# A change to a kernel

A Trainium2 kernel in raw Bass. Each change is traced through the code before it is run; then its result is given, and at the end why.

## The inputs

The reference program's inputs, by name, type and shape:

~~~text
x: float32 [4, 512, 128]
ctx_1024: float32 [4, 32, 128]
mask_BxSxS2_bf1: bool [4, 512, 32]
mask_BxS2_bf1: bool [4, 32]
mask_BxS2_ff1: float32 [4, 32]
L0_xattn_qkv_w: float32 [384, 128]
L0_xattn_qkv_b: float32 [384]
L0_xattn_sa_out_w: float32 [128, 128]
L0_xattn_sa_out_b: float32 [128]
L0_xattn_in_proj_w: float32 [384, 128]
L0_xattn_in_proj_b: float32 [384]
L0_xattn_mha_out_w: float32 [128, 128]
L0_xattn_mha_out_b: float32 [128]
L0_xattn_lin1_w: float32 [512, 128]
L0_xattn_lin1_b: float32 [512]
L0_xattn_lin2_w: float32 [128, 512]
L0_xattn_lin2_b: float32 [128]
L0_xattn_ln1_g: float32 [128]
L0_xattn_ln1_b: float32 [128]
L0_xattn_ln2_g: float32 [128]
L0_xattn_ln2_b: float32 [128]
L0_xattn_ln3_g: float32 [128]
L0_xattn_ln3_b: float32 [128]
L0_ffn_w_switch: float32 [128, 8]
L0_ffn_b_switch: float32 [8]
L0_ffn_w1: float32 [8, 128, 512]
L0_ffn_b1: float32 [8, 512]
L0_ffn_w2: float32 [8, 512, 128]
L0_ffn_b2: float32 [8, 128]
L1_xattn_Wq: float32 [128, 128]
L1_xattn_Wkv: float32 [128, 256]
L1_xattn_Wo: float32 [128, 128]
L1_ffn_slot_query: float32 [1, 16, 128]
L1_ffn_d_Wq: float32 [128, 128]
L1_ffn_d_Wk: float32 [128, 128]
L1_ffn_d_Wv: float32 [128, 128]
L1_ffn_d_Wo: float32 [128, 128]
L1_ffn_d_bq: float32 [128]
L1_ffn_d_bk: float32 [128]
L1_ffn_d_bv: float32 [128]
L1_ffn_d_bo: float32 [128]
L1_ffn_c_Wq: float32 [128, 128]
L1_ffn_c_Wk: float32 [128, 128]
L1_ffn_c_Wv: float32 [128, 128]
L1_ffn_c_Wo: float32 [128, 128]
L1_ffn_c_bq: float32 [128]
L1_ffn_c_bk: float32 [128]
L1_ffn_c_bv: float32 [128]
L1_ffn_c_bo: float32 [128]
L1_ffn_e_ln_g: float32 [16, 128]
L1_ffn_e_ln_b: float32 [16, 128]
L1_ffn_e_W1: float32 [16, 128, 512]
L1_ffn_e_b1: float32 [16, 512]
L1_ffn_e_Wg: float32 [16, 128, 512]
L1_ffn_e_bg: float32 [16, 512]
L1_ffn_e_W2: float32 [16, 512, 128]
L1_ffn_e_b2: float32 [16, 128]
L2_xattn_Wq: float32 [64, 128]
L2_xattn_Wk: float32 [64, 128]
L2_xattn_Wv: float32 [64, 128]
L2_xattn_Wout: float32 [128, 64]
L2_ffn_w_g: float32 [128, 8]
L2_ffn_c_fc: float32 [8, 128, 512]
L2_ffn_c_proj: float32 [8, 512, 128]
L3_xattn_wq: float32 [128, 128]
L3_xattn_bq: float32 [128]
L3_xattn_wk: float32 [128, 128]
L3_xattn_bk: float32 [128]
L3_xattn_wv: float32 [128, 128]
L3_xattn_bv: float32 [128]
L3_xattn_wo: float32 [128, 128]
L3_xattn_bo: float32 [128]
L3_ffn_router_w: float32 [8, 128]
L3_ffn_w1: float32 [8, 128, 256]
L3_ffn_b1: float32 [8, 256]
L3_ffn_w2: float32 [8, 256, 128]
L3_ffn_b2: float32 [8, 128]
~~~

## The kernel

This version passes the check below. Parts that the changes do not touch are left out, as marked.

~~~python
from contextlib import ExitStack
import numpy as np
import concourse.bass as bass
from concourse import mybir
ALU = mybir.AluOpType
ACT = mybir.ActivationFunctionType
AX = mybir.AxisListType
F32 = mybir.dt.float32
BF16 = mybir.dt.bfloat16
F32R = mybir.dt.float32r
U8 = mybir.dt.uint8
U32 = mybir.dt.uint32
P = 128
B = 4
S = 512
D = 128
NK = 32
C = S // P
E = 8
# ... lines 20 to 27 left out
ATT = {
# ... lines 29 to 45 left out
def attention(n):
    a = ATT[n]
    return ([("score", n, u) for u in range(a["nu"])] + [("maxima", n)]
            + [("prob", n, g) for g in range(0, a["G"], a["at_once"])] + [("mix", n), ("turn", "mix" + n, D, None, None)])
# ... lines 50 to 64 left out
SEQ2 = [("project", "CBq"), *attention("CB"), ("out", "CBo"),
        ("stats", "out", "x"), ("scale", "xn"), ("turn", "xn", D, None, None), *folded("L2"),
        ("stats", "out2", "x"), ("scale", "xs"), ("turn", "xs", D, None, None), ("router", "wr2"),
        ("choose", "m2"), ("count", "m2"), ("place", "m2")]
SEQ3 = [("sum",), ("stats", "m2", "x"), ("scale", "xn"), ("turn", "xn", D, None, "L3"), ("project", "L3q"), *attention("L3"),
# ... lines 70 to 75 stand in the diff
BUSY_RETURN = 40
EB_IN = 16 * (B + 2)
SENT = 16 * (2 * B * C + 2)
# ... lines 79 to 84 left out
MIX_TURN = {q[3:]: i for i, q in enumerate(ALL_TURNS) if q.startswith("mix")}
def tiles_of(k):
    return BY_TOKEN[ALL_TURNS[k][3:]] if ALL_TURNS[k].startswith("mix") else tuple(range(B))
# ... lines 88 to 171 left out
def build(nc, ins, out):
    ctx = ExitStack()
    with ctx:
# ... lines 175 to 179 left out
        def sem(name):
            return ctx.enter_context(nc.semaphore(name))
        x = sb("x", [P, B * C, D])
        r_ = sb("r", [P, B * C * (D + 1)])
# ... lines 184 to 188 left out
        xT = sb("xT", [P, B, S])
        qTR = under("qTR", [P, B, S])
        qT = sb("qT", [P, B, S])
        bigR = under("bigR", [P, 4, B, S])
        rank_hot = under("rank_hot", [P, B * C, P], BF16)
        big = sb("big", [P, 4, B, S])
# ... lines 195 to 207 left out
        moe_r = under("moe_r", [P, E, 1024])
        moe_w = sb("moe_w", [P, E, 1024])
        RING = 5
        SLOT_BUFS = 12
        ring_r = under("ring_r", [P, RING, 3 * 512])
# ... lines 213 to 218 left out
        kvR = under("kvR", [P, B, ATT["L3"]["R"]])
# ... lines 220 to 233 left out
        KR["L3"] = kvR
# ... lines 235 to 239 left out
        rz = sb("rz", [P, S])
        ring_flat = ring[:, :, :].rearrange("p a b -> p (a b)")
        w3 = moe_w[:, 0:E // 2, :].rearrange("p a (c n) -> p (a c) n", c=2)
        w1_high = {"m2": ring_r[:, :, :].rearrange("p a b -> p (a b)")[:, 0:E * 512].rearrange("p (e n) -> p e n", e=E),
# ... lines 244 to 249 stand in the diff
        rep = sb("rep", [P, B, P])
        vr = sb("vr", [P, B, D])
        st = sb("st", [P, B * C, 6])
# ... lines 253 to 258 left out
        kf_t = xT[:, 0, 0:2 * B * NK]
# ... lines 260 to 276 left out
        gate = sb("gate", [P, B * C, E])
# ... lines 278 to 283 left out
        rank = sb("rank", [P, B * C])
        dest_f = sb("dest_f", [P, 2, 5])
        dest = sb("dest", [P, 2 * E * 5], U32)
# ... lines 287 to 292 stand in the diff
        dm = sb("dm", [P, B, 2])
        dsum = sb("dsum", [P, B, 2])
# ... lines 295 to 301 left out
        flat = big[:, :, :, :].rearrange("p a b n -> p (a b n)")
# ... lines 303 to 310 left out
        xg_high = bigR[:, :, :, :].rearrange("p a b n -> p (a b n)")[:, 1290:2570].rearrange("p (g n) -> p g n", g=2)
# ... lines 312 to 315 left out
        ysb = qT[:, :, :].rearrange("p a b -> p (a b)")[:, 0:1280].rearrange("p (g n) -> p g n", g=2)
        row_d = nc.dram_tensor("row0", (B * S, D), F32, kind="Internal").ap()
# ... lines 318 to 323 stand in the diff
        ld_w2 = sem("ld_w2")
        ld_c = sem("ld_c")
# ... lines 326 to 342 left out
        ld_x = tile_sems("ld_x")
        back = tile_sems("back")
# ... lines 345 to 352 left out
        s_mm, s_max = tile_sems("s_mm"), tile_sems("s_max")
        m_turned, mT_ready = sem("m_turned"), sem("mT_ready")
# ... lines 355 to 361 stand in the diff
        dq_mm, qblk_ready, dv_mm, dv_sb, da_mm, att_ready = (
            sem(n) for n in ("dq_mm", "qblk_ready", "dv_mm", "dv_sb", "da_mm", "att_ready"))
        dmax, dnorm, dp_mm, dp_sb = (tile_sems(n) for n in ("dmax", "dnorm", "dp_mm", "dp_sb"))
        nm_ready, tok_act = sem("nm_ready"), sem("tok_act")
        kb_ready, kr_ready, b3_in, split = sem("kb_ready"), sem("kr_ready"), sem("b3_in"), sem("split")
        x_high, x_low, low_ready = sem("x_high"), sem("x_low"), sem("low_ready")
        x3_dve, x3_gain = sem("x3_dve"), sem("x3_gain")
# ... lines 369 to 374 stand in the diff
            lo, hi = COL_AT[name]
            return col[:, lo + i:lo + i + (n or 1)]
# ... lines 377 to 380 left out
        ident = K("ident")
        def bc(ap, shape, axes):
            for i in axes:
                ap = ap.unsqueeze(i)
            return ap.to_broadcast(shape)
        units0 = {"m0": 0, "whole": 4 * E, "m2": 4 * E + C * B}
        done0 = {"m0": 0, "whole": E, "m2": E + B}
        cols = lambda c: slice(P * c, P * c + P)
# ... lines 389 to 407 left out
        PLACED = {"m0": dict(cap=CAP0, eg=2, ranks=1, whole=0), "m2": dict(cap=CAP2, eg=1, ranks=2, whole=1)}
        for a in PLACED.values():
            a["nb"] = a["cap"] // P
            a["n"] = E - a["whole"]
            a["steps"] = a["cap"] // P
            a["groups"] = a["n"] // a["eg"]
# ... lines 414 to 419 stand in the diff
            return big[:, 2:4, t, :].rearrange("p g (c n) -> p g c n", c=C)[:, :, c, :]
        def moe_load(sp, name, w, F, done):
# ... lines 422 to 427 left out
        def diagonal(j):
            if j < 24:
                return ring_flat[:, E * 512 + B * D + P * j:E * 512 + B * D + P * (j + 1)]
            return kr_w[:, S + P * (j - 24):S + P * (j - 23)] if j < 28 else rz[:, P * (j - 28):P * (j - 27)]
        def stores(name, experts):
            before = 0 if name == "m0" else 16 * PLACED["m0"]["nb"] * E // 2
            return before + 16 * PLACED[name]["nb"] * experts
        @block.sync
        def _(sp):
            for t in range(B):
                sp.dma_start(x[:, C * t:C * t + C, :], ins["x"][t].rearrange("(c p) d -> p c d", p=P)).then_inc(ld_x[t], 16)
            sp.dma_start(row[:, 0:ROW_1], ins["row"][:, 0:ROW_1].to_broadcast([P, ROW_1])).then_inc(ld_r0, 16)
            sp.dma_start(sq[:, SQ_AT["L0q"][0]:SQ_AT["L0o"][1]], ins["sq"][:, SQ_AT["L0q"][0]:SQ_AT["L0o"][1]]).then_inc(ld_w, 16)
            sp.dma_start(row[:, ROW_1:], ins["row"][:, ROW_1:].to_broadcast([P, ROW_N - ROW_1])).then_inc(ld_r, 16)
# ... lines 442 to 453 left out
            sp.dma_start(mask2[:, :, :], ins["mask2"].to_broadcast([P, B * NK]).rearrange("p (b k) -> p b k", b=B)).then_inc(ld_s, 16)
            sp.dma_start(mask3[:, :, :], ins["mask3"].to_broadcast([P, B * NK]).rearrange("p (b k) -> p b k", b=B)).then_inc(ld_s, 16)
# ... lines 456 to 470 left out
            def rows_away():
                for t in range(B):
                    sp.wait_ge(tok_ready, 4 * ROW_TURN + t + 1)
                    sp.wait_ge(tok_act, 4 * ROW_SCALE + t + 1)
                    sp.dma_start(row_d[t * S:(t + 1) * S, :].rearrange("(c p) d -> p c d", p=P), xn[:, C * t:C * t + C, :]).then_inc(rows_eb_out, 16)
            def placed_traffic(name, k):
# ... lines 477 to 480 left out
                for g in range(a["groups"] if name == "m2" else 0):
                    if g >= 2:
                        sp.wait_ge(gT_s, g0 + g - 1)
                    rows = slice((a["whole"] + g) * a["gb"] * P, (a["whole"] + g + 1) * a["gb"] * P)
                    sp.dma_start(xg[:, g % 2, 0:a["gb"] * (D + 1)].rearrange("p (b d) -> p b d", d=D + 1),
                                 tok_d[name][rows, :].rearrange("(p b) d -> p b d", p=P)).then_inc(g_ld[g % 2], 16)
                for i in range(2):
                    sp.wait_ge(gy_st[i], stores(name, (a["n"] + 1 - i) // 2))
                for t in range(B):
                    if name == "m0":
                        sp.dma_start(yg0[:, C * t:C * t + C, :], res_d[name][t * S:(t + 1) * S, :].rearrange("(c p) d -> p c d", p=P)).then_inc(back[t], 16)
                    else:
                        sp.dma_start(yg[:, t, :, :, :].rearrange("p k c d -> p (k c) d"),
                                     res_d[name][2 * t * S:2 * (t + 1) * S, :].rearrange("(p a) d -> p a d", p=P)).then_inc(back[t], 16)
# ... lines 495 to 500 left out
            sp.wait_ge(att_ready, B)
# ... lines 502 to 505 left out
                slot_load(q)
            sp.wait_ge(ey_use, EY_ALL)
# ... lines 508 to 515 stand in the diff
        def _(pe):
            mm = nc.tensor.matmul
            n = dict(turn=0, proj=0, smax=0, att=0, blk=0, g=0, h=0, normed=0, after_average=0, mix=0)
# ... lines 519 to 522 left out
            def turn(src, width, affine, fold):
                k = n["turn"]
                n["turn"] += 1
                mixes = src.startswith("mix")
# ... lines 527 to 544 left out
            def project(name):
# ... lines 546 to 548 left out
                width = w.shape[1]
                def stage(t):
                    pe.wait_ge(xT_ready, turns(k, t))
                    mm(ps[2 * t + 1][0:width, :], w, xT[:, t, :], start=True, stop=True).then_inc(proj_mm, 1)
                return stage
            def out_tokens(name):
                w = wout[name]
                width = w.shape[0]
# ... lines 557 to 568 left out
            def up(f):
                k, blk = n["turn"] - 1, n["blk"]
                n["blk"] += 1
                def stage(t):
# ... lines 573 to 577 left out
                    mm(ps[2 * t + 1 - f % 2][:, :], W("L0l1")[:, cols(f)], xT[:, t, :], start=True, stop=True).then_inc(blk_mm[t], 1)
# ... lines 579 to 618 left out
            def prob(name, g0):
# ... lines 620 to 623 left out
                rows = PD // a["G"]
# ... lines 625 to 638 left out
            def mix(name):
# ... lines 640 to 646 left out
                def stage(t):
                    pe.wait_ge(kv_ready, KV[name] + 1)
                    pe.wait_ge(blk_sb[t], blk)
                    if t in BY_TOKEN[name]:
                        for c in range(C):
# ... lines 652 to 654 left out
                            if c % 2:
                                last.then_inc((z_mm, av_mm)[c // 2], 1)
# ... lines 657 to 660 left out
                    last.then_inc(z_mm, 1)
# ... lines 662 to 759 left out
            def fuse():
                def stage(t):
                    if t == 0:
# ... lines 763 to 765 left out
                        mm(ps[7][:, D:2 * D], V("L0bv").to_broadcast([P, P]), W("L0so"), start=True, stop=True).then_inc(fuse_mm, 1)
# ... lines 767 to 774 left out
            def sum_fetched():
                def stage(t):
                    pe.wait_ge(back[t], 16 * 2)
# ... lines 778 to 782 left out
            make = dict(sum=sum_fetched, turn=turn, project=project, fuse=fuse, keys=keys, out=out_tokens, up=up, down=down, score=score, maxima=maxima, prob=prob,
                        mix=mix, fscore=fscore, fsoft=fsoft, fout=fout, router=router, values=values, dscore=dscore, dturn=dturn,
# ... lines 785 to 799 left out
            def fold_weights():
# ... lines 801 to 804 left out
                low, high = slice(0, 64), slice(64, P)
# ... lines 806 to 832 left out
            def whole_expert(loaded):
                pe.wait_ge(loaded, 32 * E)
                pe.wait_ge(split, 8)
                def hidden(t):
                    pe.wait_ge(low_ready, t + 1)
                    for f in range(4):
                        if t >= 1:
                            pe.wait_ge(h_act, n["h"] - 3)
# ... lines 841 to 844 left out
                def results(t, units):
                    pe.wait_ge(h_act, units)
# ... lines 847 to 858 left out
            def placed(name, k, loaded, bias, prepares):
# ... lines 860 to 875 left out
                g0, h0 = n["g"], n["h"]
                pe.wait_ge(loaded, 32 * E)
                if name == "m2":
                    pe.wait_ge(split, 8)
# ... lines 880 to 887 left out
                        last = nc.tensor.transpose(ps[b // 4][:, cols(b % 4)], xg[:, g % 2, b * (D + 1):b * (D + 1) + D] if name == "m2" else xg0[:, g * gb + b, :], ident)
                    last.then_inc(gT_m, 1)
                    n["g"] += 1
                def hidden(i, between=None):
# ... lines 892 to 896 left out
                    for f in range(4):
# ... lines 898 to 901 left out
                        for j in range(a["pieces"]):
                            u = n["h"] - h0
                            if u >= 4:
                                pe.wait_ge(h_act, n["h"] - 3)
                            tokens = slice(at + j * N, at + (j + 1) * N)
                            if name == "m2":
                                high, low = w1_high[name][:, e, cols(f)], w1_low[name][:, e, cols(f)]
# ... lines 909 to 918 left out
                def results(i, units, blocks=range(nb)):
                    e = i + a["whole"]
                    pe.wait_ge(h_act, units)
                    for b in blocks:
# ... lines 923 to 929 left out
                        if bias is not None:
                            last = mm(o, ident[0:E, e:e + 1].to_broadcast([E, P]), bias[:, :], start=False, stop=True)
# ... lines 932 to 936 left out
                early = a["n"] - 2 if name == "m2" else a["n"]
# ... lines 938 to 946 left out
            def mix_product(e, t, f, bank):
                product(bank, w1_high["m3"][:, e, cols(f)], w1_low["m3"][:, e, cols(f)], qTR[:, t, :], xnR[:, t, :])
                n["h"] += 1
            mix_units = []
            def first():
                def stage(t):
# ... lines 953 to 959 stand in the diff
                return stage
            make["first"] = first
            def mixture(w, F, loaded, bias):
                FC = F // P
                units = list(mix_units)
                def hidden(i):
                    e, t = divmod(i, B)
                    for f in range(FC):
# ... lines 968 to 984 stand in the diff
                    pe.wait_ge(y_used, 3)
                    nc.tensor.transpose(ps[6][:, 0:P], gate[:, :, :].rearrange("p a b -> p (a b)"), ident).then_inc(gT_mm, 1)
                def bias_rows(tiles):
                    pe.wait_ge(gT_sb, 1)
                    for t in tiles:
                        if t != 1:
                            pe.wait_ge(y_used, (4, 0, 5, 6)[t])
                        mine = slice(C * E * t, C * E * (t + 1))
                        mm(ps[7 - t % 2][:, :], gateT[mine, :], bias[mine, :, :].rearrange("p c d -> p (c d)"),
                           start=True, stop=True).then_inc(gb_mm, 1)
                pe.wait_ge(loaded, 32 * E)
# ... lines 996 to 1002 stand in the diff
                        bias_rows((2, 3))
                    outputs(i)
                    if i == B - 1:
# ... lines 1006 to 1011 stand in the diff
                pe.wait_ge(slot_rows, 1)
                nc.tensor.transpose(ps[1][:, 0:P], hrow, ident).then_inc(slot_mm, 1)
# ... lines 1014 to 1020 left out
                for i in range(2 * SE):
                    k, gated, j = i // 8, i // 4 % 2, i % 4
                    e = 4 * k + j
                    last = mm(ps[3 + gated][quad(j), :], hTm[:, quad(e)], unit(i), start=k == 0, stop=k == QK - 1)
                    if i == 2 * SE - 1:
                        last.then_inc(slot_mm, 1)
                    elif i % 3 == 2:
                        last.then_inc(ey_use, 1)
                pe.wait_ge(slot_rows, 3)
                for f in range(4):
                    last = nc.tensor.transpose(ps[6][:, cols(f)], uu[:, cols(f)], ident)
# ... lines 1032 to 1041 left out
                nc.tensor.transpose(ps[7][:, 0:P], orow[:, :], ident).then_inc(slot_mm, 1)
# ... lines 1043 to 1046 left out
            pe.wait_ge(back[0], 16)
# ... lines 1048 to 1056 left out
        def _(act):
            A = nc.scalar.activation
            n = dict(turn=0, proj=0, blk=0, h=0, moe=0, norm=0, scale=0, smax=0, soft=0)
            def turn(src, width, affine, fold):
                k = n["turn"]
                n["turn"] += 1
                def stage(t):
# ... lines 1064 to 1066 left out
                    if affine:
                        A(xT[:, t, :], ps[2 * t][:, :], ACT.Identity, bias=V("b" + affine), scale=V("g" + affine)).then_inc(xT_ready, 1)
                    elif src == "soft":
                        A(big[:, 0, t, 256:256 + P * width], ps[2 * t][:, 0:P * width], ACT.Identity).then_inc(xT_ready, 1)
                    else:
                        A(xT[:, t, :], ps[2 * t][:, :], ACT.Identity).then_inc(xT_ready, 1)
                        if k == LAST_TURN:
                            A(qTR[:, t, :], ps[2 * t][:, :], ACT.Identity).then_inc(x_high, 1)
                return stage
            def project(name):
# ... lines 1077 to 1079 left out
                def stage(t):
                    act.wait_ge(proj_mm, 4 * k + t + 1)
                    A(qT[:, t, :], ps[2 * t + 1][:, :], ACT.Identity, bias=V(bias) if bias else 0.0).then_inc(proj_ready, 1)
# ... lines 1083 to 1086 left out
            def prob(name, g0):
# ... lines 1088 to 1091 left out
                def stage(t):
# ... lines 1093 to 1095 left out
                    for g in range(g0, g0 + m):
                        act.wait_ge(blk_mm[t], blk + g - g0 + 1)
                        A(big[0:RB, g, t, :], ps[2 * t + 1 - g % 2][0:RB, :], ACT.Exp, bias=bias, scale=a["scale"]).then_inc(blk_sb[t], 1)
                return stage
            def fsoft(name):
                smax, f = n["smax"], n["soft"]
                n["soft"] += 1
                def stage(t):
                    act.wait_ge(s_max[t], smax)
                    A(soft(name, t), soft(name, t), ACT.Exp, scale=ATT[name]["scale"]).then_inc(f_exp, 1)
# ... lines 1106 to 1108 left out
            def up(f):
                blk = n["blk"]
                n["blk"] += 1
                def stage(t):
                    act.wait_ge(blk_mm[t], blk + 1)
                    A(big[:, f, t, :], ps[2 * t + 1 - f % 2][:, :], ACT.Relu, bias=V("L0bl1", f)).then_inc(blk_sb[t], 1)
# ... lines 1115 to 1123 left out
            def dturn(g):
                def stage(t):
                    act.wait_ge(dp_mm[t], g + 1)
                    A(big[:, 2 + g, t, :], ps[2 * t + 1 - g][:, :], ACT.Identity).then_inc(dp_sb[t], 1)
# ... lines 1128 to 1142 left out
            def round_keys(name):
                a = ATT[name]
                act.wait_ge(kb_ready, KV[name] + 1)
                A(KR[name][0:a["PD"], :, :], KB[name][0:a["PD"], :, :], ACT.Identity).then_inc(kr_ready, 1)
# ... lines 1147 to 1153 left out
            def chances():
                act.wait_ge(gate_e, n["moe"] + 1)
                A(ga[:, :, :], ga[:, :, :], ACT.Exp).then_inc(gate_ep, 1)
                n["moe"] += 1
            def whole_high():
                for t in range(B):
                    act.wait_ge(xT_ready, turns(WHOLE_TURN, t))
                    A(qTR[:, t, :], xT[:, t, :], ACT.Identity).then_inc(x_high, 1)
            def whole_expert(fn):
                for t in range(B):
                    if t >= 2:
                        act.wait_ge(gy_mm, done0["whole"] + t - 1)
                    for f in range(4):
                        act.wait_ge(h_mm, n["h"] + 1)
                        A(hid[:, t % 2, f, 0:S], ps[2 + f][:, :], fn).then_inc(h_act, 1)
                        n["h"] += 1
            def placed(name, k, fn, bias):
                a = PLACED[name]
                for i in range(a["n"]):
                    e = i + a["whole"]
                    if name == "m2" and i == 2:
                        round_keys("L3")
                    if i >= 2 or name == "m2":
                        act.wait_ge(gy_mm, done0[name] + (a["steps"] * (i - 1) if i else -1))
                    for f in range(4):
                        for j in range(a["pieces"]):
                            u = n["h"] - units0[name]
                            act.wait_ge(h_mm, n["h"] + 1)
                            A(hid[:, i % 2, f, j * a["N"]:(j + 1) * a["N"]], ps[2 + u % 4][:, 0:a["N"]], fn,
                              bias=V(bias, e * 4 + f) if bias else 0.0).then_inc(h_act, 1)
                            n["h"] += 1
            def mix_unit(e, t, f):
                act.wait_ge(h_mm, n["h"] + 1)
                bank = ps[2 * t + f] if e == 0 else ps[(2 * (e * B + t) + f) % 6]
                A(big[:, 2 * (e % 2) + f, t, :], bank[:, :], ACT.Gelu, bias=V("m3b1", 2 * e + f)).then_inc(h_act, 1)
                n["h"] += 1
            def first():
                def stage(t):
                    for f in range(2):
                        mix_unit(0, t, f)
# ... lines 1194 to 1199 stand in the diff
                        A(gateT, ps[6][:, 0:P], ACT.Identity).then_inc(gT_sb, 1)
                    if i >= AHEAD:
# ... lines 1202 to 1207 stand in the diff
            act.wait_ge(minus_half, 1)
            A(early[:, :], half[:, 0:1], ACT.Identity)
            act.wait_ge(ld_c, 32)
# ... lines 1211 to 1214 left out
            A(eu, uu, ACT.Silu).then_inc(e_silu, 1)
            act.wait_ge(e_h, 2)
            A(eg, gg, ACT.Silu).then_inc(e_silu, 1)
# ... lines 1218 to 1222 left out
            placed("m2", 1, ACT.Gelu, None)
            wavefront(make, SEQ3)
            chances()
            mixture()
        @block.vector
        def _(dve):
            v = nc.vector
            n = dict(chain=0, out=0, smax=0, att=0, lg=0, norm=0, fold=0, two=0, mix=0, soft=0)
            nb = B * C
            def link(i):
                n["chain"] += 1
                i.then_inc(dve_chain, 1)
                dve.wait_ge(dve_chain, n["chain"])
            def chunks(t):
                return slice(C * t, C * t + C)
            def stats(added, dst):
# ... lines 1239 to 1243 left out
                def stage(t):
# ... lines 1245 to 1247 left out
                    if added == "out":
                        dve.wait_ge(out_mm, 4 * out_k + t + 1)
                        bank = ps[2 * t + 1]
# ... lines 1251 to 1269 left out
                    else:
                        dve.wait_ge(ld_x[t], 16)
# ... lines 1272 to 1316 left out
            def fscore(name):
                n["smax"] += 1
                smax, H = n["smax"], ATT[name]["H"]
                def stage(t):
# ... lines 1321 to 1326 left out
                    v.tensor_tensor(soft(name, t), soft(name, t), bc(top, [P, C, H, NK], [3]), ALU.subtract).then_inc(s_max[t], 1)
                return stage
            def fsoft(name):
                f, H = n["soft"], ATT[name]["H"]
                n["soft"] += 1
                def stage(t):
                    dve.wait_ge(f_exp, 4 * f + t + 1)
                    total = rs[:, chunks(t), 0:H]
                    link(v.tensor_reduce(total, soft(name, t), AX.X, ALU.add))
                    link(v.reciprocal(total, total))
                    v.tensor_tensor(soft(name, t), soft(name, t), bc(total, [P, C, H, NK], [3]), ALU.mult).then_inc(tok_ready, 1)
                return stage
            def mix(name):
# ... lines 1340 to 1344 left out
                def by_token(t):
                    if name == "L0":
                        dve.wait_ge(res_ready, 4 * (fold - 1) + t + 1)
                    for j in range(2):
                        dve.wait_ge((z_mm, av_mm)[j], 4 * k + t + 1)
# ... lines 1350 to 1357 left out
                def stage(t):
# ... lines 1359 to 1361 left out
                    dve.wait_ge(z_mm, 4 * k + t + 1)
# ... lines 1363 to 1366 left out
                    v.tensor_tensor(xT[:, t, :], ps[2 * t][:, :], rz[:, :], ALU.mult).then_inc(tok_ready, 1)
                return stage
            def router(name):
                k = n["lg"]
                n["lg"] += 1
                def stage(t):
# ... lines 1373 to 1376 left out
                    elif name == "wr3":
                        v.tensor_copy(lg[:, chunks(t), :], s_).then_inc(lg_read, 1)
# ... lines 1379 to 1381 left out
            def values():
                def stage(t):
                    dve.wait_ge(dv_mm, t + 1)
                    v.tensor_copy(r[:, chunks(t), :], ps[2 * t][:, :].rearrange("p (c d) -> p c d", c=C)).then_inc(dv_sb, 1)
# ... lines 1386 to 1394 left out
            def dturn(g):
                def stage(t):
                    dve.wait_ge(blk_sb[t], dblk0 + g + 1)
                    link(v.reciprocal(drs[:, t, g:g + 1], dsum[:, t, g:g + 1]))
                    v.tensor_scalar(big[:, g, t, :], big[:, g, t, :], drs[:, t, g:g + 1], None, ALU.mult).then_inc(dnorm[t], 1)
                return stage
            def daverage():
                def stage(t):
# ... lines 1403 to 1409 left out
                    v.tensor_scalar(a_, a_, V("Dbv"), None, ALU.add).then_inc(att_ready, 1)
# ... lines 1411 to 1454 left out
            def prepared(name):
# ... lines 1456 to 1468 left out
                RB, PD = a["RB"], a["PD"]
# ... lines 1470 to 1476 left out
            def fuse():
                def stage(t):
                    if t == 0:
                        dve.wait_ge(fuse_mm, 1)
                        v.tensor_tensor(W("L0v"), ps[7][:, 0:D], ident, ALU.add).then_inc(fused, 1)
# ... lines 1482 to 1537 left out
            def second_largest():
                v.scalar_tensor_tensor(out=lg2[:, :, :], in0=oh[:, 0:nb, :], scalar=-BIG, in1=lg[:, :, :],
                                       op0=ALU.mult, op1=ALU.add)
                v.tensor_tensor(ga[:, :, :], lg[:, :, :], bc(gm[:, :], [P, nb, E], [2]), ALU.subtract).then_inc(gate_e, 1)
                n["two"] += 1
            def whole_low_of(t):
                dve.wait_ge(x_high, t + 1)
                if t >= 2:
                    dve.wait_ge(h_mm, units0["whole"] + C * (t - 1))
                v.tensor_tensor(whole_low[:, t % 2, :], xT[:, t, :], qTR[:, t, :].bitcast(F32), ALU.subtract).then_inc(low_ready, 1)
            def whole_out(t):
                dve.wait_ge(gy_mm, done0["whole"] + t + 1)
                v.tensor_copy(whole_y[:, chunks(t), :], ps[6 + t % 2][:, :].rearrange("p (c d) -> p c d", c=C)).then_inc(gy_sb, 1)
            def evacuate(name, k):
# ... lines 1552 to 1554 left out
                def group(g):
                    dve.wait_ge(gT_m, g0 + g + 1)
                    if g >= 2:
                        dve.wait_ge(h_mm, units0[name] + 4 * a["pieces"] * eg * (g - 1))
# ... lines 1559 to 1575 left out
                for i_ in range(a["n"]):
# ... lines 1577 to 1579 left out
                    if name == "m2":
# ... lines 1581 to 1583 left out
                        for j in range(2 * nb * i_ // a["n"], 2 * nb * (i_ + 1) // a["n"]):
                            i = v.tensor_scalar(diagonal(j), ident, wgt[:, j:j + 1], None, ALU.mult)
# ... lines 1586 to 1597 left out
            def fetched(name, t):
                dve.wait_ge(back[t], 16)
# ... lines 1600 to 1603 left out
            def add_bias_rows():
                for t in range(B):
                    dve.wait_ge(gb_mm, t + 1)
# ... lines 1607 to 1624 stand in the diff
            slot_queries()
            v.tensor_scalar(drop[:, :], rank[:, :], float(CAP0), None, ALU.is_gt)
            v.tensor_scalar(wgt[:, 0:nb], rank[:, :], float(CAP0), None, ALU.is_le)
# ... lines 1628 to 1639 left out
            link(v.tensor_scalar(hrow, orow[:, :], mv[:, 0, 0:1], rstd[:, 0:1], ALU.subtract, ALU.mult))
# ... lines 1641 to 1643 left out
            dve.wait_ge(slot_zero, 1)
# ... lines 1645 to 1649 left out
            dve.wait_ge(e_silu, 2)
            v.tensor_tensor(uu, eu, eg, ALU.mult).then_inc(slot_rows, 1)
            dve.wait_ge(slot_mm, 4)
            dve.wait_ge(slot_zero, 2)
# ... lines 1654 to 1690 left out
            evacuate("m2", 1)
            v.tensor_tensor(b2_blocks, bc(b2m3[:, :], [P, C, D], [1]), bc(K("chunk"), [P, C, D], [2]), ALU.mult)
            wavefront(make, SEQ3, "mix")
# ... lines 1694 to 1705 left out
            link(v.tensor_tensor(lg2[:, :, :], lg2[:, :, :], ga[:, :, :], ALU.mult))
            link(v.tensor_reduce(gs[:, :], lg2[:, :, :], AX.X, ALU.add))
            link(v.tensor_scalar(gs[:, :], gs[:, :], 1e-9, None, ALU.add))
# ... lines 1709 to 1718 stand in the diff
            heads_in = keys_in.rearrange("p (b k) -> p b k", b=B)
            n = dict(norm=0, chain=0, turn=0, scale=0)
            residual = []
            def link(i):
                n["chain"] += 1
                i.then_inc(pool_chain, 1)
                pool.wait_ge(pool_chain, n["chain"])
            def rstd_of(rows, t, width, done):
                tt = slice(C * t, C * t + width)
                link(g_.tensor_scalar(rstd[0:rows, tt], mv[0:rows, tt, 1], EPS, None, ALU.add))
                g_.tensor_tensor(rstd[0:rows, tt], rstd[0:rows, tt], half[0:rows, 0:width], ALU.pow).then_inc(done, 1)
            def stats(added, dst):
                n["norm"] += 1
                k = n["norm"]
                def stage(t):
# ... lines 1734 to 1736 left out
                    g_.tensor_scalar(rstd[:, tt], mv[:, tt, 1], EPS, None, ALU.add).then_inc(pool_chain, 1)
                    g_.tensor_scalar(negmean[:, tt], mv[:, tt, 0], -1.0, None, ALU.mult)
                    pool.wait_ge(pool_chain, n["chain"])
                    g_.tensor_tensor(rstd[:, tt], rstd[:, tt], half[:, :], ALU.pow).then_inc(rstd_ready[t], 1)
                    pool.wait_ge(rstd_ready[t], k)
                    g_.tensor_tensor(negmean[:, tt], negmean[:, tt], rstd[:, tt], ALU.mult).then_inc(nm_ready, 1)
# ... lines 1743 to 1767 left out
            def gain():
                k = n["scale"] - 1
                def stage(t):
# ... lines 1771 to 1773 left out
                    g_.tensor_tensor(xn[:, tt, :], xn[:, tt, :], bc(ROW("g3"), [P, C, D], [1]), ALU.mult).then_inc(x3_gain, 1)
                return stage
            def up(f):
# ... lines 1777 to 1780 left out
                def stage(t):
                    tt = slice(C * t, C * t + C)
                    g_.tensor_tensor(x[:, tt, :], x[:, tt, :], bc(ROW("b3"), [P, C, D], [1]), ALU.add).then_inc(b3_in, 1)
                return stage
            def maxima(name):
                if name not in ("CB", "L3"):
                    return None
                mix, w, width, loaded = ("m2", moe_w, 512, ld_m2) if name == "CB" else ("m3", w3, 256, ld_m3)
                def stage(t):
                    if t == 0:
                        pool.wait_ge(loaded, 32 * E)
                    for e in (2 * t, 2 * t + 1):
# ... lines 1793 to 1798 stand in the diff
                    return None
                def stage(t):
                    pool.wait_ge(x_high, B + t + 1)
                    g_.tensor_tensor(xnR[:, t, :], xT[:, t, :], qTR[:, t, :].bitcast(F32), ALU.subtract).then_inc(x_low, 1)
                return stage
            def choose(name):
                def stage(t):
                    pool.wait_ge(oh_ready, t + 1)
                    tt = slice(C * t, C * t + C)
                    g_.tensor_tensor(named[:, tt, :, :], bc(oh[:, tt, :], [P, C, 2, E], [2]),
# ... lines 1809 to 1811 left out
            def gather():
                pool.wait_ge(rows_ready, 1)
                pool.wait_ge(rows_eb_out, 16 * B)
                for e in range(E):
                    g_.indirect_dma_start(out=xg0[:, e, :], out_offset=None, in_=row_d,
                                          in_offset=bass.IndirectOffsetOnAxis(ap=rows_at[:, e:e + 1], axis=0), bounds_check=B * S - 1,
# ... lines 1818 to 1852 left out
            def values_by_heads(name):
# ... lines 1854 to 1868 left out
                g_.tensor_copy(VZ[name][:, :, :, a["hb"] * dh:], bc(sel, [P, nz, G, a["hb"]], [1, 1])).then_inc(kv_ready, 1)
# ... lines 1870 to 1892 left out
            g_.memset(zero[:, D:D + 1], SKIP).then_inc(zeroed, 1)
            g_.memset(attT[:, :], 0.0).then_inc(zeroed, 1)
            g_.memset(half[:, :], -0.5).then_inc(minus_half, 1)
# ... lines 1896 to 1903 left out
            g_.memset(hTm[:, :], 0.0).then_inc(slot_zero, 1)
# ... lines 1905 to 1907 left out
            g_.memset(uTm[:, :, :], 0.0).then_inc(slot_zero, 1)
# ... lines 1909 to 1914 left out
            for j in range(B * C, 2 * B * C):
                send("m2", j)
            pool.wait_ge(sent, SENT)
# ... lines 1918 to 1923 stand in the diff
    i = {k: np.asarray(v) for k, v in inputs.items()}
    T = lambda a: a.T
# ... lines 1926 to 1951 left out
    rows = {
# ... lines 1953 to 1959 left out
    m3 = i["mask_BxS2_ff1"]
# ... lines 1961 to 1985 left out
~~~

## The check

Each version is built for the chip and then run in the instruction-level simulator with its race detector on. The run must end, and the outputs must be finite and agree with the reference within bounds. A version can fail by a data race, a semaphore race, a deadlock, NaN or inf, wrong values, a read of memory that it has not written, or a refusal by the build. The simulator fills memory that was never written with NaN and refuses most reads of bytes that still belong to an earlier tile.

## Change 1, to the kernel above

~~~diff
--- before.py
+++ after.py
@@ -70,6 +70,8 @@
         ("out", "L3o"), ("stats", "out", "x"), ("scale", "xn"), ("turn", "xn", D, None, None), ("router", "wr3"), ("gap",), ("first",)]
 AHEAD = 2 * B
 LEAD = 6
+BY_ROWS = (0, 7)
+FLIPPED = [i for i in range(B, 7 * B)]
 NORM_X3 = 4
 ACT_SHARE = 2
 BUSY = 14
@@ -244,6 +246,10 @@
                    "m3": moe_r[:, E // 2:E // 2 + E // 4, :].rearrange("p a (c n) -> p (a c) n", c=4)}
         w1_low = {"m2": moe_r[:, :, 0:512],
                   "m3": moe_r[:, 0:E // 2, :].rearrange("p a (c n) -> p (a c) n", c=2)[:, :, 0:256]}
+        w2_high = moe_r[:, E // 2 + E // 4:, :].rearrange("p a (c n) -> p (a c) n", c=4)
+        w2_low = moe_r[:, 0:E // 2, :].rearrange("p a (c n) -> p (a c) n", c=2)[:, :, 256:512]
+        act_high = [kvR, ring_r[:, :, :].rearrange("p a b -> p (a b)")[:, E * 512:E * 512 + B * S].rearrange("p (b s) -> p b s", b=B)]
+        gate_rows = ring_flat[:, 0:2 * B * S].rearrange("p (b k s) -> p b k s", b=B, k=2)
         VB["L3"] = ring_flat[:, E * 512:E * 512 + B * D].rearrange("p (b w) -> p b w", b=B)
         KB["L3"] = r.rearrange("p (b c) d -> p b (c d)", b=B)
         kts = sb("kts", [P, B * NK])
@@ -287,6 +293,8 @@
         zero = sb("zero", [P, D + 1])
         drop = sb("drop", [P, B * C])
         gateT = r_[:, 0:P]
+        gated = r_[:, S:3 * S].rearrange("p (k s) -> p k s", k=2)
+        total = xT
         b2_blocks = rep[:, :, :]
         qblk = sb("qblk", [P, SE, SLOTS])
         dqT = sb("dqT", [P, SLOTS])
@@ -318,6 +326,7 @@
         tok_d = {"m2": nc.dram_tensor("tok2", (E * CAP2, D + 1), F32, kind="Internal").ap()}
         res_d = {"m0": nc.dram_tensor("res0", (B * S, D), F32, kind="Internal").ap(),
                  "m2": nc.dram_tensor("res2", (2 * B * S, D), F32, kind="Internal").ap()}
+        gate_d = nc.dram_tensor("gate_d", (B * E * C, P), F32, kind="Internal").ap()
         ps = [ctx.enter_context(nc.psum_tensor(f"ps{i}", [P, 512], F32)) for i in range(8)]
         ld_vo = sem("ld_vo")
         ld_w = sem("ld_w")
@@ -355,7 +364,7 @@
         blk_mm, blk_sb = tile_sems("blk_mm"), tile_sems("blk_sb")
         av_mm = sem("av_mm")
         f_mm, f_sb, f_exp = sem("f_mm"), sem("f_sb"), sem("f_exp")
-        z_mm = sem("z_mm")
+        z_mm, gates_away = sem("z_mm"), sem("gates_away")
         h_mm, h_act, y_mm, y_used = sem("h_mm"), sem("h_act"), sem("y_mm"), sem("y_used")
         lg_mm, oh_ready, cum_mm = sem("lg_mm"), sem("oh_ready"), sem("cum_mm")
         gate_e, gate_ep, gate_ready, gT_mm, gT_sb, gb_mm = (sem(n) for n in ("gate_e", "gate_ep", "gate_ready", "gT_mm", "gT_sb", "gb_mm"))
@@ -369,6 +378,11 @@
         o_var, o_rstd = sem("o_var"), sem("o_rstd")
         slot_mm, slot_rows, slot_zero, e_h, e_silu, ey_use = (
             sem(n) for n in ("slot_mm", "slot_rows", "slot_zero", "e_h", "e_silu", "ey_use"))
+        high_act, HIGH_ACT = e_silu, 2
+        high_dve, HIGH_DVE = low_ready, B
+        rest_ready, REST = slot_zero, 2
+        total_ready, TOTAL = att_ready, B
+        gate_in, GATE_IN = back, 16 * 2
         def W(name):
             return sq[:, slice(*SQ_AT[name])]
         def V(name, i=0, n=None):
@@ -414,6 +428,7 @@
             a["gb"] = a["nb"] * a["eg"]
             a["pieces"] = 1 if a["cap"] <= 512 else 2
             a["N"] = a["cap"] // a["pieces"]
+        mix_h0 = units0["m2"] + 4 * PLACED["m2"]["pieces"] * PLACED["m2"]["n"]
         def soft(name, t):
             return big[:, 0, t, 0:C * ATT[name]["R"]].rearrange("p (c h k) -> p c h k", c=C, h=ATT[name]["H"])
         def probs_T(t, c):
@@ -508,8 +523,17 @@
             moe_load(sp, "m2", moe_w, 512, ld_m2)
             placed_traffic("m2", 1)
             moe_load(sp, "m3", w3, 256, ld_m3)
+            sp.wait_ge(gT_sb, 1)
+            sp.dma_start(gate_d, gateT).then_inc(gates_away, 16)
+            sp.wait_ge(gates_away, 16)
+            rows = gate_d.rearrange("(t c e) p -> t e c p", t=B, c=C)
+            for i in FLIPPED:
+                e, t = divmod(i, B)
+                if e >= 3:
+                    sp.wait_ge(y_used, i - B + 1)
+                sp.dma_start(gate_rows[:, t, e % 2, :].rearrange("p (c n) -> p c n", c=C), rows[t, e].unsqueeze(0).to_broadcast([P, C, P])).then_inc(gate_in[t], 16)
             for t in range(B):
-                sp.wait_ge(y_used, E * B + t + 1)
+                sp.wait_ge(y_used, E * B + 2 * t + 2)
                 sp.dma_start(out[t].rearrange("(c p) d -> p c d", p=P), x[:, C * t:C * t + C, :]).then_inc(rows_eb_out, 16)
             sp.wait_ge(rows_eb_out, EB_IN + 16 * B)
         @block.tensor
@@ -953,7 +977,7 @@
                     pe.wait_ge(x_low, t + 1)
                     pe.wait_ge(lg_read, t + 1)
                     if t == 0:
-                        pe.wait_ge(split, 16)
+                        pe.wait_ge(split, 16 + E - len(BY_ROWS))
                     for f in range(2):
                         mix_product(0, t, f, ps[2 * t + f][:, :])
                     mix_units.append(n["h"])
@@ -968,17 +992,38 @@
                         pe.wait_ge(h_act, n["h"] - 5)
                         mix_product(e, t, f, ps[(i * FC + f) % 6][:, :])
                     return n["h"]
-                def outputs(i):
+                def bank_free(q):
+                    if q >= B:
+                        pe.wait_ge(y_used, B + q - 1)
+                    elif q >= 2:
+                        pe.wait_ge(y_used, q - 1)
+                    return ps[7 - q % 2 if q >= B else 6 + q % 2]
+                def outputs_by_rows(i, q):
                     pe.wait_ge(h_act, units[i])
-                    if i >= B:
-                        pe.wait_ge(y_used, B + i - 1)
-                    elif i >= 2:
-                        pe.wait_ge(y_used, i - 1)
+                    bank = bank_free(q)
                     e = i // B
                     for c in range(C):
                         for f in range(FC):
-                            last = mm(ps[7 - i % 2 if i >= B else 6 + i % 2][:, cols(c)], big[:, FC * (e % 2) + f, i % B, cols(c)],
+                            last = mm(bank[:, cols(c)], big[:, FC * (e % 2) + f, i % B, cols(c)],
                                       w[:, e, F + P * f:F + P * f + P], start=f == 0, stop=f == FC - 1)
+                    last.then_inc(y_mm, 1)
+                def outputs(i):
+                    e, t = divmod(i, B)
+                    if e in BY_ROWS:
+                        return outputs_by_rows(i, i)
+                    pe.wait_ge(rest_ready, REST + FC * (i - B + 1))
+                    bank = bank_free(i)
+                    for f in range(FC):
+                        rest = bigR[:, FC * (e % 2) + f, t, :]
+                        mm(bank[:, :], w2_high[:, e, cols(f)], act_high[f][:, t, :], start=f == 0, stop=False)
+                        mm(bank[:, :], w2_high[:, e, cols(f)], rest, start=False, stop=False)
+                        last = mm(bank[:, :], w2_low[:, e, cols(f)], act_high[f][:, t, :], start=False, stop=f == FC - 1)
+                    last.then_inc(y_mm, 1)
+                def totals_turned(t, q):
+                    pe.wait_ge(total_ready, TOTAL + len(FLIPPED) - 2 * B + t + 1)
+                    bank = bank_free(q)
+                    for c in range(C):
+                        last = nc.tensor.transpose(bank[:, cols(c)], total[:, t, cols(c)], ident)
                     last.then_inc(y_mm, 1)
                 def gates_turned():
                     pe.wait_ge(gate_ready, 1)
@@ -996,7 +1041,7 @@
                 for i in range(B, LEAD):
                     units.append(hidden(i))
                 pe.wait_ge(h_act, units[B - 1])
-                for i in range(E * B):
+                for i in range((E - 1) * B):
                     if i == B:
                         bias_rows((0, 1))
                         units.append(hidden(i + LEAD))
@@ -1006,6 +1051,9 @@
                         gates_turned()
                     if i != B and i + LEAD < E * B:
                         units.append(hidden(i + LEAD))
+                for t in range(B):
+                    outputs_by_rows((E - 1) * B + t, (E - 1) * B + 2 * t)
+                    totals_turned(t, (E - 1) * B + 2 * t + 1)
             def slot_experts():
                 pe.wait_ge(att_ready, B)
                 mm(ps[0][:, 0:D], attT[:, :], W("Do"), start=True, stop=True).then_inc(slot_mm, 1)
@@ -1194,6 +1242,13 @@
                 return stage
             make["first"] = first
             def mixture():
+                h0 = n["h"] - 2 * B
+                def high(i):
+                    t = i % B
+                    act.wait_ge(h_act, h0 + 2 * i + 1)
+                    if i >= 2 * B:
+                        act.wait_ge(y_mm, i - B + 1)
+                    A(act_high[0][:, t, :], big[:, 2 * (i // B % 2), t, :], ACT.Identity).then_inc(high_act, 1)
                 for i in range(B, E * B):
                     if i == LEAD + B - 1:
                         act.wait_ge(gT_mm, 1)
@@ -1202,6 +1257,8 @@
                         act.wait_ge(y_mm, i - AHEAD + 1)
                     for f in range(2):
                         mix_unit(i // B, i % B, f)
+                    if i - 1 in FLIPPED:
+                        high(i - 1)
             act.dma_start(con[:, :], ins["con"]).then_inc(ld_c, 16)
             act.dma_start(sq[:, 0:SQ_AT["L0so"][1]], ins["sq"][:, 0:SQ_AT["L0so"][1]]).then_inc(ld_vo, 16)
             act.dma_start(col[:, :], ins["col"]).then_inc(ld_c, 16)
@@ -1607,18 +1664,59 @@
                     dve.wait_ge(y_used, t + 1)
                     v.tensor_tensor(x[:, chunks(t), :], x[:, chunks(t), :],
                                     ps[7 - t % 2][:, :].rearrange("p (c d) -> p c d", c=C), ALU.add).then_inc(y_used, 1)
-            def experts(e):
+            def weighted(i, q):
+                e, t = divmod(i, B)
+                dve.wait_ge(y_mm, q + 1)
+                if e:
+                    dve.wait_ge(y_used, B + q)
+                bank = ps[7 - q % 2 if e else 6 + q % 2]
+                for c in range(C):
+                    last = v.scalar_tensor_tensor(out=x[:, C * t + c, :], in0=bank[:, cols(c)],
+                                                  scalar=gate[:, C * t + c, e:e + 1], in1=x[:, C * t + c, :],
+                                                  op0=ALU.mult, op1=ALU.add)
+                last.then_inc(y_used, 1)
+            def high(i):
+                if i not in FLIPPED:
+                    return
+                e, t = divmod(i, B)
+                dve.wait_ge(h_act, mix_h0 + 2 * i + 2)
+                if i >= 2 * B:
+                    dve.wait_ge(y_mm, i - B + 1)
+                v.tensor_copy(act_high[1][:, t, :], big[:, 2 * (e % 2) + 1, t, :]).then_inc(high_dve, 1)
+            def gated_add(i):
+                e, t = divmod(i, B)
+                dve.wait_ge(y_used, B + i + 1)
+                if e == 2:
+                    dve.wait_ge(y_used, B + i - B + 1)
+                else:
+                    dve.wait_ge(total_ready, TOTAL + i - 3 * B + 1)
+                v.tensor_tensor(total[:, t, :], total[:, t, :], gated[:, i % 2, :], ALU.add).then_inc(total_ready, 1)
+            def gated_product(i):
+                e, t = divmod(i, B)
+                dve.wait_ge(y_mm, i + 1)
+                dve.wait_ge(gate_in[t], GATE_IN + 16 * e)
+                if i >= 2 * B + 2:
+                    dve.wait_ge(total_ready, TOTAL + i - 2 - 2 * B + 1)
+                o = total[:, t, :] if e == 1 else gated[:, i % 2, :]
+                v.tensor_tensor(o, ps[7 - i % 2][:, :], gate_rows[:, t, e % 2, :], ALU.mult).then_inc(y_used, 1)
+                if i > 2 * B:
+                    gated_add(i - 1)
+            def mixture():
+                for i in range(B):
+                    weighted(i, i)
+                    high(i + B)
+                add_bias_rows()
+                for i in FLIPPED:
+                    gated_product(i)
+                    high(i + B)
+                gated_add(FLIPPED[-1])
                 for t in range(B):
-                    i = e * B + t
-                    dve.wait_ge(y_mm, i + 1)
-                    if e:
-                        dve.wait_ge(y_used, i + 1)
-                    bank = ps[7 - i % 2 if e else 6 + i % 2]
-                    for c in range(C):
-                        last = v.scalar_tensor_tensor(out=x[:, C * t + c, :], in0=bank[:, cols(c)],
-                                                      scalar=gate[:, C * t + c, e:e + 1], in1=x[:, C * t + c, :],
-                                                      op0=ALU.mult, op1=ALU.add)
-                    last.then_inc(y_used, 1)
+                    q = (E - 1) * B + 2 * t
+                    weighted((E - 1) * B + t, q)
+                    dve.wait_ge(y_mm, q + 2)
+                    dve.wait_ge(y_used, B + q + 1)
+                    v.tensor_tensor(x[:, chunks(t), :], x[:, chunks(t), :],
+                                    ps[7 - (q + 1) % 2][:, :].rearrange("p (c d) -> p c d", c=C), ALU.add).then_inc(y_used, 1)
             wavefront(make, SEQ0, "mix")
             rows_of()
             fold_keys()
@@ -1709,10 +1807,7 @@
             link(v.reciprocal(gs[:, :], gs[:, :]))
             v.tensor_tensor(gate[:, :, :], lg2[:, :, :], bc(gs[:, :], [P, nb, E], [2]), ALU.mult).then_inc(gate_ready, 1)
             dve.wait_ge(gate_ready, 1)
-            experts(0)
-            add_bias_rows()
-            for e in range(1, E):
-                experts(e)
+            mixture()
         @block.gpsimd
         def _(pool):
             g_ = nc.gpsimd
@@ -1793,6 +1888,9 @@
                         link(g_.tensor_copy(w1_high[mix][:, e, :], w[:, e, 0:width]))
                         g_.tensor_tensor(w1_low[mix][:, e, :], w[:, e, 0:width], w1_high[mix][:, e, :].bitcast(F32),
                                          ALU.subtract).then_inc(split, 1)
+                        if mix == "m3" and e not in BY_ROWS:
+                            link(g_.tensor_copy(w2_high[:, e, :], w[:, e, width:2 * width]))
+                            g_.tensor_tensor(w2_low[:, e, :], w[:, e, width:2 * width], w2_high[:, e, :].bitcast(F32), ALU.subtract).then_inc(split, 1)
                 return stage
             def router(name):
                 if name != "wr3":
@@ -1918,6 +2016,12 @@
             by_heads("L3")
             deliver("m2", 1)
             wavefront(make, SEQ3)
+            for i in FLIPPED:
+                e, t = divmod(i, B)
+                for f in range(2):
+                    pool.wait_ge((high_act, high_dve)[f], (HIGH_ACT, HIGH_DVE)[f] + i - B + 1)
+                    act = big[:, 2 * (e % 2) + f, t, :]
+                    g_.tensor_tensor(bigR[:, 2 * (e % 2) + f, t, :], act, act_high[f][:, t, :].bitcast(F32), ALU.subtract).then_inc(rest_ready, 1)
 def kernel(**inputs):
     import concourse.bacc as _bacc
     from concourse.bass_utils import run_bass_kernel_spmd as _run
~~~

### Trace

**Step 1. The hunks in order.**
- Constants: BY_ROWS=(0,7), FLIPPED=4..27 (experts 1 to 6).
- Views: w2_high and w2_low in moe_r, act_high in kvR and ring_r, gate_rows in ring_flat[0:4096], gated=r_[512:1536], total=xT.
- DRAM gate_d [128,128]; semaphore gates_away.
- Reused semaphores with bases: e_silu+2, low_ready+4, slot_zero+2, att_ready+4, back[t]+32. Also mix_h0.
- SP: stores gateT, loads 24 broadcast gate tiles, new wait for the output stores.
- PE: split target 22, flipped outputs (three products per f), turned totals in the last rounds, banks 6 and 7.
- ACT: high(i) copies for f=0.
- DVE: weighted, high, gated_product, gated_add, mixture.
- Pool: splits the second weights of 6 experts, then forms the rests in bigR.

**Step 2. Weight splits.** moe_r[:, 6:] holds 2·1024 = 2048 columns, or 8 experts of 256. w2_low takes columns 256:512 of each 512-wide expert row. Expert 7 and expert 0 are skipped, and outputs_by_rows still reads the unsplit `w[:, e, F + P * f:...]`. Increments of split: 8 (m2) + 8 (m3) + 6 = 22, which equals `16 + E - len(BY_ROWS)`. The pool waits for `loaded` ≥ 32·E, and SP issues m3 only after placed_traffic("m2") has waited for every stored result, so the m2 weights are finished with.

**Step 3. Flipped product shapes.** Stationary w2_high[:, e, cols(f)] is [128,128], moving act_high[f][:, t, :] is 512 wide provided ATT["L3"]["R"] is 512 (that line is left out). The output is 512 fp32, one bank. start is at f=0's first matmul and stop at f=1's last. All operands come from the R views. act_high[1] covers ring elements 4096:6144 and gate_rows covers 0:4096, which are disjoint.

**Step 4. Can PE, ACT, DVE and pool block each other?** ACT calls high(4) after mix_unit(5), and the value becomes 3. The pool wants 2+4-3 = 3. DVE high(4) follows weighted(0) and gives low_ready 5; the pool wants 4+1 = 5. Rests f=0,1 bring slot_zero to 4, and PE wants 2+2·1 = 4. Middle, i=12: ACT's high waits y_mm ≥ 9, that is output 8; PE has issued hidden(13) at trip 7. DVE's high(12) follows product 8. Last, i=27: high(27) follows mix_unit(28), whose hidden was issued at trip 22 and which needs y_mm ≥ 21. gates_turned is issued at trip 3 before hidden(9), and ACT waits gT_mm at i=9. No cycle appears.

**Step 5. Are act_high and big overwritten early?** act_high for tile t is rewritten at i after y_mm ≥ i-3, so output i-4 is complete; the pool's read of it preceded rest_ready, which PE waited for. ACT rewrites big at i+8 after y_mm ≥ i+1, which orders the pool, DVE and PE reads of i. `if i >= AHEAD` closes it.

**Step 6. Banks 6 and 7.** bank_free(4) waits y_used ≥ 7, which is the bias add for t=2, the last user of bank 7. bank_free(5) waits 8 for bank 6. q=12 waits 15; product 10 brings y_used to 4+10+1 = 15. The tail: q=28 waits 31 (product 26), q=29 waits 32, q=35 waits 38. DVE's weighted(28, 28) wants 32, reached by product 27. SP's output for t=0 wants 34, after weighted and the total add; t=3 wants 40. The numbers agree.

**Step 7. gated and total.** product(10) waits total_ready ≥ 4+1, add(8), which was issued after product(9). add(8) waits y_used ≥ 13 (product 8) and ≥ 9 (product 4). add(12) waits for add(8) through total_ready ≥ 5. Adds 8..27 number 20; totals_turned(0) wants 4+24-8+1 = 21, and add(24) is the 17th, giving 21. Consistent.

**Step 8. The gate layout.** gateT rows run (t c e), and the rearrangement `"(t c e) p -> t e c p"` matches. The store is waited for by `sp.wait_ge(gates_away, 16)` before any load reads gate_d. Slot reuse: e=3, t=0 (i=12) waits y_used ≥ 9, which is product 4, the last reader of slot 1. The bytes are protected against early overwriting.

**Step 9. Does the arrival count name one load?** Base value of back[t] is 32, already waited for by PE in `sum_fetched`. SP then runs:
- i=4 (e=1, t=0): DMA into slot 1, `.then_inc(gate_in[t], 16)`, to 48.
- i=5,6,7: tiles 1 to 3.
- i=8 (e=2, t=0): DMA into slot 0, same back[0], to 64.

The only guard is `if e >= 3`, so nothing waits between i=4 and i=8. Both can be in flight on back[0]. DVE's product 4 waits `dve.wait_ge(gate_in[t], GATE_IN + 16 * e)` = 48. The sixteen increments that take 32 to 48 may come partly from the e=2 load. The Trainium skill, on why a DMA increments by 16, states exactly this: a count for DMA k can be filled by early engine completions of DMA k+1 sharing the semaphore. Its HWDGE ordering passage also denies FIFO completion for DMAs of one issuing engine.

**Step 10. Does another wait order them?** For product 4 to run, y_mm ≥ 5 is needed; that comes from PE and says nothing about SP's loads. SP could be past i=8 well before, since it only needed gT_sb and gates_away, and y_used was not consulted. Later: i=12 (e=3, t=0) waits for product 4 only, so the e=2 load may be unfinished; product 8's wait for 64 can be met by the e=3 load's increments. The pattern recurs for every tile, up to e=6.

**Step 11. Is this how the rest of the file counts?** The printed m2 fetch uses `g_ld[g % 2]` and issues g only after `gT_s` shows g-2 was read, so each has one load in flight per semaphore. ld_c is waited for at 32, the sum of its loads. The gate loads have two slots but one semaphore per tile, unlike that.

**Step 12. Weighing.** The deadlock, bank and overwrite counts close. The shared back[t] is left: two unordered loads, with an intermediate wait that either can meet. It is in the program order on every schedule, so a detector should report it on product 4's wait. The unordered read of gate_rows behind it is a consequence of the same fault. Forecast: a semaphore race.

Verdict before the run: it fails with a semaphore race (chance of passing: 14 in 100).

### Result

The version failed with a semaphore race.

~~~text
SemaphoreRace: DVE (I-5831) waits for semaphore $147 back0 >= 48, which can be met by SP (I-220) (incremented it to 48) and also by SP (I-224) (incremented it to 64): on hardware the wait may pass after either.
~~~

## Why change 1 failed

Another version passed the same check. Against the failing version:

~~~diff
--- before.py
+++ after.py
@@ -382,7 +382,7 @@
         high_dve, HIGH_DVE = low_ready, B
         rest_ready, REST = slot_zero, 2
         total_ready, TOTAL = att_ready, B
-        gate_in, GATE_IN = back, 16 * 2
+        gate_in, GATE_IN = (ld_x, back), (16, 16 * 2)
         def W(name):
             return sq[:, slice(*SQ_AT[name])]
         def V(name, i=0, n=None):
@@ -531,7 +531,7 @@
                 e, t = divmod(i, B)
                 if e >= 3:
                     sp.wait_ge(y_used, i - B + 1)
-                sp.dma_start(gate_rows[:, t, e % 2, :].rearrange("p (c n) -> p c n", c=C), rows[t, e].unsqueeze(0).to_broadcast([P, C, P])).then_inc(gate_in[t], 16)
+                sp.dma_start(gate_rows[:, t, e % 2, :].rearrange("p (c n) -> p c n", c=C), rows[t, e].unsqueeze(0).to_broadcast([P, C, P])).then_inc(gate_in[e % 2][t], 16)
             for t in range(B):
                 sp.wait_ge(y_used, E * B + 2 * t + 2)
                 sp.dma_start(out[t].rearrange("(c p) d -> p c d", p=P), x[:, C * t:C * t + C, :]).then_inc(rows_eb_out, 16)
@@ -1694,7 +1694,7 @@
             def gated_product(i):
                 e, t = divmod(i, B)
                 dve.wait_ge(y_mm, i + 1)
-                dve.wait_ge(gate_in[t], GATE_IN + 16 * e)
+                dve.wait_ge(gate_in[e % 2][t], GATE_IN[e % 2] + 16 * ((e + 1) // 2))
                 if i >= 2 * B + 2:
                     dve.wait_ge(total_ready, TOTAL + i - 2 - 2 * B + 1)
                 o = total[:, t, :] if e == 1 else gated[:, i % 2, :]
~~~

The gate loads for one tile share `back[t]`. `sum_fetched` waits for 32 on it. SP then issues i=4 (e=1, t=0), which brings `back[0]` to 48, and i=8 (e=2, t=0), which brings it to 64. The guard `if e >= 3` holds neither, so both can be in flight. These are I-220 and I-224. `gated_product(4)` waits `dve.wait_ge(gate_in[t], GATE_IN + 16 * e)`, which is 48, and the second load's increments can help to reach it.

The repair gives each slot parity its own semaphore. Odd experts stay on `back[t]`, base 32, with waits of 48, 64 and 80. Even experts use `ld_x[t]`, base 16 from the x load, with waits of 32, 48 and 64. The next load on the same semaphore, i+8, waits for y_used ≥ i+5, and product i raises y_used to exactly i+5 after its own gate wait. One load per semaphore is then in flight, so this is a cure.

The rule is in the message and in the Trainium skill, on why a DMA increments its semaphore by 16. Engines finish independently, and early completions of a later DMA fill the count. The skill reports stale partitions from this on trn2, so a chip could multiply by gate rows not yet landed (not run).

The trace in hindsight. The forecast was right. Step 9 decided it: base 32, one load to 48, the next to 64, and no wait between i=4 and i=8. The message prints the same semaphore, threshold and two end values. Step 10's extension also holds: i=12 waits for y_used ≥ 9, which is product 4, so the e=2 and e=3 loads can overlap. The message does not report the unordered gate-row read it named as a consequence. The passing version still reads the gate rows, and no race was reported there. Step 3 leaned on the unprinted `ATT["L3"]["R"]`, as it said. The passing version keeps the lines that steps 4 to 7 count, so the result settles for the simulator that they do not deadlock or collide.

To carry over. When loads into two alternating slots are added, check whether two can be in flight on one semaphore with a wait for the intermediate count. The slot-reuse guard protects the bytes, but with a wait for the intermediate count arrival needs a semaphore per slot, or the later load ordered after the wait or after the earlier load's completion.
